# A change to a kernel

A Trainium2 kernel in raw Bass. Each change is traced through the code before it is run; then its result is given, and at the end why.

## The inputs

The reference program's inputs, by name, type and shape:

~~~text
x: float32 [3125, 128]
src: int32 [100000]
dst: int32 [100000]
L0_gnn_kernel: float32 [128, 128]
L0_gnn_kernel_attention: float32 [256, 1]
L1_gnn_Wm1: float32 [256, 256]
L1_gnn_bm1: float32 [256]
L1_gnn_Wm2: float32 [256, 256]
L1_gnn_bm2: float32 [256]
L1_gnn_Wm3: float32 [256, 128]
L1_gnn_bm3: float32 [128]
L1_gnn_Wn1: float32 [256, 256]
L1_gnn_bn1: float32 [256]
L1_gnn_Wn2: float32 [256, 128]
L1_gnn_bn2: float32 [128]
~~~

## The kernel

This version passes the check below. Parts that the changes do not touch are left out, as marked.

~~~python
import concourse.bass as bass
from concourse import mybir
from contextlib import ExitStack
import math
P = 128
N = 3125
D = 128
H = 256
E = 100000
NBLK, BLK = 25, 125
TILES = 784
QROWS, QTILES = 112, 7
# ... lines 13 to 18 left out
WIN = 25
SBLK, SW = 5, 625
WM = WIN * SBLK
# ... lines 22 to 24 left out
NWIN = N // WIN
WPB = BLK // WIN
# ... lines 27 to 37 left out
BPT = 4
TURNS_A = (NBLK - 1) // BPT
BANK_BLKS = 3
CH = -(-NBLK // BANK_BLKS)
# ... lines 42 to 75 left out
        self.sem = ctx.enter_context(nc.semaphore(name))
        self.n = 0
    def inc(self, instruction, by=1):
# ... lines 79 to 81 left out
def index_tables(nc, src, dst, x, w0, att, T, scr_tile, scr_dst, scr_win, scr_pass, scr_eye, table_b):
    with ExitStack() as ctx:
        def sb(name, shape, dt):
            return ctx.enter_context(nc.sbuf_tensor(name, shape, dt))
# ... lines 86 to 118 left out
        zpad = sb("zpad", [NPAD - N, 3 * H], bf16)
# ... lines 120 to 160 left out
        def _(pool):
            pool.memset(onesf[:, :], 1.0).then_inc(iota_done, 1)
            pool.wait_ge(iota_done, 1)
            pool.affine_select(out=T.ident[:, :], in_=onesf[:, :], compare_op=ALU.is_equal, fill=0.0, base=0,
# ... lines 165 to 170 left out
            for out, pattern, base, mult in ((up1[:, :], [[1, TILES]], 1, 0), (down[:, :], [[-1, TILES]], TILES, 0),
                                             (edge[:, :], [[WIN, 2]], 0, WIN),
                                             (steps[:, :], [[GW, STEPS]], 0, 0)):
                pool.iota(out, pattern, base=base, channel_multiplier=mult,
# ... lines 175 to 181 left out
        def _(sp):
# ... lines 183 to 199 left out
            sp.dma_start(mmb[:, :, :], scr_tile.rearrange("c (o t) -> o c t", o=1).broadcast_to([P, 2, TILES])).then_inc(range_back, 16)
# ... lines 201 to 210 left out
            with nc.allow_non_contiguous_dma(reason="a few hundred words"):
                sp.dma_start(scr_win.rearrange("(q c) -> q c", c=1), wtabi[0:NWIN, :], allow_slow_non_contiguous=True).then_inc(windows_out, 16)
# ... lines 213 to 216 left out
            sp.dma_start(T.win_tab[0:1, 0:NWIN], scr_win.rearrange("(o n) -> o n", o=1)).then_inc(tables_back, 16)
            sp.wait_ge(tables_out, 32)
            sp.dma_start(base_all[:, :], scr_pass[1:2, :].broadcast_to([P, GROUPS])).then_inc(tables_back, 16)
# ... lines 220 to 225 left out
        def _(dve):
            def step(ins):
                dve.wait_ge(step_done.sem, step_done.inc(ins))
# ... lines 229 to 231 left out
            step(dve.memset(T.win_tab[:, NWIN:NWIN + WPB], 0))
# ... lines 233 to 241 left out
            step(dve.tensor_scalar(e_blk[:, :], keys[:, 2, :], 1678.0, None, ALU.mult))
            step(dve.tensor_single_scalar(e_blk[:, :], e_blk[:, :], 20, ALU.logical_shift_right))
            step(dve.tensor_copy(blkf[:, :], e_blk[:, :]))
            dve.scalar_tensor_tensor(keys[:, 1, :], blkf[:, :], -float(SW), keys[:, 2, :], ALU.mult, ALU.add).then_inc(keys_ready, 1)
            dve.scalar_tensor_tensor(keys[:, 0, :], keys[:, 3, :], float(SBLK), blkf[:, :], ALU.mult, ALU.add).then_inc(keys_ready, 1)
# ... lines 247 to 249 left out
            step(dve.scalar_tensor_tensor(junk[:, :], mmb[:, 0, :], edge[:, 1:2], up1[:, :], ALU.is_lt, ALU.mult))
            step(dve.tensor_reduce(best[:, 1:2], junk[:, :], AX.X, ALU.max))
            step(dve.scalar_tensor_tensor(junk[:, :], mmb[:, 1, :], edge[:, 0:1], down[:, :], ALU.is_ge, ALU.mult))
            step(dve.tensor_reduce(best[:, 0:1], junk[:, :], AX.X, ALU.max))
            step(dve.tensor_scalar(wtab[:, 0:1], best[:, 0:1], -1.0, float(TILES), ALU.mult, ALU.add))
# ... lines 255 to 257 left out
            step(dve.scalar_tensor_tensor(wtab[:, 0:1], wtab[:, 0:1], float(PACK), wtab[:, 1:2], ALU.mult, ALU.add))
# ... lines 259 to 262 left out
            step(dve.tensor_tensor(gspan[:, :], gbt[:, 1, :], gbt[:, 0, :], ALU.subtract))
# ... lines 264 to 272 left out
            dve.tensor_scalar(a1b[:, :], onesf[:, :], wk[:, D:D + 1], None, ALU.mult).then_inc(a1b_ready, 1)
# ... lines 274 to 279 left out
            step(dve.tensor_tensor(T.edge_keys[:, 3, 0:TILES].rearrange("p (g k) -> p g k", k=GT),
                                   T.edge_keys[:, 3, 0:TILES].rearrange("p (g k) -> p g k", k=GT),
                                   base_all[:, :].rearrange("p (g o) -> p g o", o=1).broadcast_to([P, GROUPS, GT]), ALU.subtract))
            step(dve.tensor_scalar(T.neg_base[:, :], base_all[:, :], -1.0, None, ALU.mult))
        @block.tensor
        def _(pe):
            pe.wait_ge(iota_done, 2)
            pe.wait_ge(w_in, 32)
            pe.transpose(psT[0][:, 0:P], w_sb[:, :], T.ident[:, :]).then_inc(k_turned, 1)
            pe.wait_ge(x_in, 32)
            for b in range(NBLK):
                if b >= 3:
                    pe.wait_ge(x_copied, b - 2)
                pe.transpose(psT[1 + b % 3][:, 0:BLK], T.x1[:, b, :], T.ident[0:BLK, 0:BLK]).then_inc(x_turned, 1)
# ... lines 294 to 297 left out
            for k in range(QTILES):
                if k >= KB:
                    pe.wait_ge(keys_read, k - KB + 1)
                for c in range(4):
                    last = pe.transpose(psK[k % KB][:, c * QROWS:(c + 1) * QROWS], keys[:, c, k * P:(k + 1) * P], T.ident[0:QROWS, 0:QROWS])
# ... lines 303 to 317 left out
        def _(act):
            act.wait_ge(k_turned, 1)
            act.activation(wT[:, :], psT[0][:, 0:P], ACT.Copy).then_inc(k_copied, 1)
            act.activation(wk[:, 0:D], w_sb[:, :], ACT.Copy).then_inc(wk_ready, 1)
            for b in range(NBLK):
                act.wait_ge(x_turned, b + 1)
                act.activation(xT[:, b * BLK:(b + 1) * BLK], psT[1 + b % 3][:, 0:BLK], ACT.Copy).then_inc(x_copied, 1)
                if b == 3:
                    act.wait_ge(ka_done, 1)
                    act.activation(wk[:, D:D + 2], psT[0][:, 256:258], ACT.Copy).then_inc(wk_ready, 1)
            for k in range(ACT_TILES):
                act.wait_ge(keys_turned, k + 1)
                act.activation(T.edge_keys[:, :, 0:TILES].rearrange("p c (q k) -> p c q k", k=QTILES)[:, :, :, k],
                               psK[k % KB][:, 0:4 * QROWS].rearrange("p (c q) -> p c q", c=4), ACT.Copy).then_inc(keys_read, 1)
            for b in range(NBLK):
                act.wait_ge(h_done, b + 1)
                act.activation(T.hx[:, b + 1, :], psT[b % 4][0:BLK, 0:D + 2], ACT.Copy).then_inc(h_copied, 1)
            for c in range(7):
                n0, n1 = c * 512, min(N, (c + 1) * 512)
                act.wait_ge(s1_done, c + 1)
                act.activation(T.s1r[:, n0:n1], psT[c % 4][:, 0:n1 - n0], ACT.Copy).then_inc(s1_copied, 1)
            act.activation(T.s2_low[:, :], T.hx[:, 1:NBLK + 1, D + 1], ACT.Copy, bias=CLIP, scale=SLOPE)
            act.activation(T.s2_up[:, :], T.hx[:, 1:NBLK + 1, D + 1], ACT.Copy, bias=CLIP)
            act.activation(T.hx[:, :, D:D + 1], onesf[0:BLK, 0:NBLK + 1].rearrange("p (b o) -> p b o", o=1), ACT.Copy)
def attention(nc, T, scr_eye, wm1, bm1, table_a, table_b):
    with ExitStack() as ctx:
        def sb(name, shape, dt, align=32):
            return ctx.enter_context(nc.sbuf_tensor(name, shape, dt, align_bytes=align))
        def sem(name):
            return ctx.enter_context(nc.semaphore(name))
# ... lines 348 to 350 left out
        xn = T.x1
# ... lines 352 to 365 left out
        psC = [ctx.enter_context(nc.psum_tensor(f"psC{i}", [P, 2, 512], fp32)) for i in range(2)]
        psO = [ctx.enter_context(nc.psum_tensor(f"psO{i}", [P, 512], fp32)) for i in range(2)]
        psX = ctx.enter_context(nc.psum_tensor("psX", [P, 512], fp32))
        psD = ctx.enter_context(nc.psum_tensor("psD", [P, 512], fp32))
        counts = cnt[:, :, :].rearrange("p s (k n) -> p s k n", k=SBLK)
        banks = [psO[0], psO[1], psX, psD]
        NB = 3
        PAIRS = -(-NBLK // 2)
        DM = 4
        DCUTS = -(-WIN // DM)
        ones = sb("ones_t", [WIN, P], fp32)
        mask = sb("mask", [P, WIN], fp32)
        node_has = sb("node_has", [WIN, NWIN], fp32)
        node_inv = sb("node_inv", [WIN, NWIN], fp32)
        spread = pr[0:WIN, 2, :].rearrange("p (m w) -> p m w", m=WIN)
        a_st = pr[:, 3, 0:NB * 2 * H].rearrange("p (s b h) -> p s b h", s=NB, b=2)
        rest = pr[:, 3, NB * 2 * H:2 * NB * 2 * H].rearrange("p (s b h) -> p s b h", s=NB, b=2)
        b_st = cnt[0:BLK, 1, 0:NB * 3 * H].bitcast(bf16).rearrange("p (s b c h) -> p s b c h", s=NB, b=2, c=3)
        w = cnt[:, 1, NB * 3 * H:NB * 3 * H + 2 * H]
        b1 = cnt[:, 1, NB * 3 * H + 2 * H:NB * 3 * H + 3 * H]
# ... lines 386 to 394 left out
        keys_shifted = sem("keys_shifted")
        ring_free = sem("ring_free")
        window_summed = sem("window_summed")
        bank_read = sem("bank_read")
        stage_out = [sem(f"stage_out{i}") for i in range(STAGES)]
        sp_order = sem("sp_order_a")
        pool_order = sem("pool_order_a")
        low_ready = sem("low_ready")
        leaky_ready = sem("leaky_ready")
        exp_ready = sem("exp_ready")
        prob_ready = sem("prob_ready")
        chunk_done = sem("chunk_done")
        chunk_added = sem("chunk_added")
        loaded = sem("loaded_t")
        mask_ready = sem("mask_ready")
        nodes_summed = sem("nodes_summed")
        spread_ready = sem("spread_ready")
        edges_summed = sem("edges_summed")
# ... lines 413 to 418 stand in the diff
        ab_done = sem("ab_done")
        a_ready = sem("a_ready")
        part_ready = [sem(f"part_ready{i}") for i in range(3)]
        rest_ready = [sem(f"rest_ready{i}") for i in range(2)]
        a_out = [sem(f"a_out{i}") for i in range(NB)]
        b_out = [sem(f"b_out{i}") for i in range(NB)]
        chain = Counted(ctx, nc, "chain_a")
        block = ctx.enter_context(nc.Block())
        def chunk(c):
            return list(range(c * BANK_BLKS, min(NBLK, (c + 1) * BANK_BLKS)))
        def pair(g):
            return list(range(2 * g, min(NBLK, 2 * g + 2)))
        def pairs_of(c):
            return [g for g in range(PAIRS) if 0 <= c < CH and pair(g)[-1] // BANK_BLKS == c]
        def some_nodes(c):
            return c * DM, min(WIN, (c + 1) * DM)
        def chunks_at(v, u):
            in_pair = (v % 2) * WPB + u
            start = sum(BANKS_AT[:in_pair])
            return range(start, start + BANKS_AT[in_pair]) if v >= 0 else ()
        def blocks(eng, body):
            for v in range(-1, TURNS_A * BPT):
                body(0, v)
        def window_loads(eng, tag):
            regs = [eng.alloc_register(f"{tag}_win{i}") for i in range(WPB)]
            def load(t, v, a, z):
                eng.reg_load(regs[a % WPB:a % WPB + z - a], T.win_tab[0:1, bass.ds(t * (BPT * WPB) + (v + 1) * WPB + a, z - a)])
            def tiles(u):
                packed = eng.snap(regs[u], min_val=1, max_val=PACK * TILES)
                first = eng.snap(packed >> 10, min_val=0, max_val=TILES - 1)
                end = eng.snap(packed & (PACK - 1), min_val=1, max_val=TILES)
                return first, end
            return load, tiles
        def windows(eng, tag, head, tile, after):
            turn = eng.alloc_register(f"{tag}_turn")
            stop = eng.alloc_register(f"{tag}_stop")
            eng.reg_mov(turn, 1)
# ... lines 456 to 475 left out
        def _(sp):
            for s in range(STAGES):
                sp.sem_inc(stage_out[s], 32)
            def body(t, v):
                for u in range(WPB):
# ... lines 481 to 486 left out
                    sp.dma_start(counts[u * WIN:u * WIN + ROWS_A, (v + 1) % 2, :, 0:SW], stage[0:ROWS_A * SBLK, w % STAGES, 0:SW]).then_inc(stage_out[w % STAGES], 16)
                    sp.dma_start(counts[u * WIN + ROWS_A:(u + 1) * WIN, (v + 1) % 2, :, 0:SW], stage[ROWS_A * SBLK:WM, w % STAGES, 0:SW]).then_inc(stage_out[w % STAGES], 16)
# ... lines 489 to 491 left out
            sp.dma_start(b1, bm1.rearrange("(o h) -> o h", o=1).broadcast_to([P, H])).then_inc(loaded, 16)
            for g in range(PAIRS):
                blks = pair(g)
                rows = slice(blks[0] * BLK, (blks[-1] + 1) * BLK)
                sp.wait_ge(a_ready, g + 1)
                for p0, p1 in ROW_PARTS:
                    sp.dma_start(table_a[rows, :].rearrange("(b p) h -> p b h", p=BLK)[p0:p1, :, :], a_st[p0:p1, g % NB, 0:len(blks), :]).then_inc(a_out[g % NB], 16)
                sp.wait_ge(part_ready[2], g + 1)
                for p0, p1 in ROW_PARTS:
                    sp.dma_start(table_b[rows, :].rearrange("(b p) h -> p b h", p=BLK)[p0:p1, :, :],
                                 b_st[p0:p1, g % NB, 0:len(blks), :, :].rearrange("p b c h -> p b (c h)")).then_inc(b_out[g % NB], 16)
# ... lines 503 to 507 left out
        def _(pool):
# ... lines 509 to 514 left out
            def pick():
                pool.memset(ones[:, :], 1.0).then_inc(mask_ready, 1)
                pool.memset(mask[:, :], 1.0).then_inc(mask_ready, 1)
                pool.wait_ge(mask_ready, 2)
                pool.affine_select(out=mask[:, :], in_=mask[:, :], compare_op=ALU.is_ge, fill=0.0, base=0,
                                   pattern=[[-SBLK, WIN]], channel_multiplier=1).then_inc(mask_ready, 1)
                pool.wait_ge(mask_ready, 3)
                pool.affine_select(out=mask[:, :], in_=mask[:, :], compare_op=ALU.is_ge, fill=0.0, base=SBLK - 1,
                                   pattern=[[SBLK, WIN]], channel_multiplier=-1).then_inc(mask_ready, 1)
# ... lines 524 to 526 left out
                pool.tensor_copy(row_at[:, w % ROWS_AT, :], T.edge_keys[:, 1, bass.ds(first, GATHERED)]).then_inc(row_ready, 1)
            pool.reg_load(regs[0:1], T.win_tab[0:1, 0:1])
            rows_of(0, 0)
            def body(t, v):
                made = t * (BPT * WPB) + (v + 1) * WPB + 1
                pool.reg_load(regs[1:WPB], T.win_tab[0:1, bass.ds(made, WPB - 1)])
                pool.reg_load(regs[0:1], T.win_tab[0:1, bass.ds(made + WPB - 1, 1)])
                for u in range(WPB):
                    w = (v + 1) * WPB + u
                    pool.wait_ge(row_ready, t * (BPT * WPB) + w + 1)
                    pool.wait_ge(head_free, t * (BPT * WPB) + w + 1)
                    pool.sem_inc(pool_order, 1)
                    for s in range(GATHERED):
                        pool.indirect_dma_start(head_n[:, w % HEADS, s, :], None, scr_eye,
                                                bass.IndirectOffsetOnAxis(ap=row_at[:, w % ROWS_AT, s:s + 1], axis=0)).then_inc(gathered[w % HEADS][s], 16)
                    rows_of(w + 1, u + 1)
                    if v == -1 and u == 1:
                        clear()
                    if v == 0 and u == 0:
                        pick()
            blocks(pool, body)
            pool.wait_ge(chunk_done, CH + TURNS_A * 2 * CH)
            pool.wait_ge(spread_ready, 4)
            pool.tensor_tensor(spread, node_inv[:, :].rearrange("p (o w) -> p o w", o=1).broadcast_to([WIN, WIN, NWIN]),
                               T.ident[0:WIN, 0:WIN].rearrange("p (m o) -> p m o", o=1).broadcast_to([WIN, WIN, NWIN]), ALU.mult).then_inc(spread_ready, 1)
            for g in range(PAIRS):
                s, i = g % NB, len(pair(g))
                pool.wait_ge(part_ready[1], g + 1)
                pool.tensor_tensor(rest[:, s, 0:i, :], rest[:, s, 0:i, :], b_st[:, s, 0:i, 1, :], ALU.subtract).then_inc(rest_ready[1], 1)
        @block.tensor
        def _(pe):
            pe.sem_inc(head_free, HEADS)
            pe.sem_inc(window_summed, HEADS)
            pe.sem_inc(ring_free, RING)
            pe.sem_inc(chunk_done, CH)
            def sum_chunk(t, v, c):
                n = (v // 2) * CH + c
                if c in (0, CUT_CH):
                    pe.wait_ge(prob_ready, (t * BPT + 2 * (v // 2)) * 2 + (5 if c == 0 else 6))
                pe.wait_ge(chunk_added, t * (2 * CH) + n + (1 if t == 0 else 1 + len(banks) - 2))
                bank = banks[n % len(banks)] if t == 0 else psO[n % 2]
                first = (v // 2) * 2
                for a, b in enumerate(chunk(c)):
                    for k in range(2):
                        last = pe.matmul(bank[0:BLK, a * W2:(a + 1) * W2], pr[:, (first + k) % PR, b * BLK:(b + 1) * BLK],
                                         hx[:, bass.ds(t * BPT + first + k, 1), 0:W2].rearrange("p o w -> p (o w)"), start=(k == 0), stop=(k == 1))
                last.then_inc(chunk_done, 1)
            def head(t, v, u, first):
                w = (v + 1) * WPB + u
                bank = psC[w % 2]
# ... lines 577 to 580 left out
                for s in range(GATHERED):
                    pe.wait_ge(gathered[w % HEADS][s], 16 * (w // HEADS) + 16)
                    for k in range(2):
                        last = pe.matmul(bank[0:WME, k, 0:HALF], head_m[:, w % HEADS, :, s], head_n[:, w % HEADS, s, k * HALF:(k + 1) * HALF],
                                         start=(s == 0), stop=True, skip_group_check=True)
                last.then_inc(head_free, 1)
            def tile(n, now, slot, t, v, u):
                bank = psC[((v + 1) * WPB + u) % 2]
# ... lines 589 to 591 left out
                for ap in (rows[0], *[c[0] for c in cols], *rows[1:], *[c[1] for c in cols]):
                    pe.lower_ap(ap)
                pe.wait_ge(ring_ready, now)
                for s in range(TPT):
                    for k in range(2):
                        last = pe.matmul(bank[0:WME, k, 0:HALF], rows[s], cols[s][k], start=False, stop=True, skip_group_check=True)
                last.then_inc(ring_free, 1)
            def after(t, v, u):
                w = (v + 1) * WPB + u
                pe.wait_ge(third_ready, t * (BPT * WPB) + w + 2)
                for k in range(2):
                    last = pe.matmul(psC[w % 2][0:WME, k, 0:HALF], head_m[:, w % HEADS, :, GATHERED], third_n[:, w % HEADS, k * HALF:(k + 1) * HALF],
                                     start=False, stop=True, skip_group_check=True)
                last.then_inc(window_summed, 1)
            blocks(pe, windows(pe, "pe", head, tile, after))
            pe.wait_ge(mask_ready, 4)
            pe.wait_ge(bank_read, NWIN + 2)
            pe.wait_ge(chunk_added, 2 * TURNS_A * CH + len(banks))
            pe.matmul(psD[0:WIN, 0:NWIN], mask[0:WM, :], T.edges_of[0:WM, :], start=True, stop=True).then_inc(nodes_summed, 1)
            for c in range(2):
                sum_chunk(TURNS_A, 0, c)
            pe.wait_ge(loaded, 32)
            for c in range(CH):
                if c + 2 < CH:
                    sum_chunk(TURNS_A, 0, c + 2)
                pe.wait_ge(rows_ready, c + 1)
                if c >= 1:
                    pe.wait_ge(x_copied, c)
                for a, b in enumerate(chunk(c)):
                    last = pe.transpose(psX[:, a * BLK:(a + 1) * BLK], xn[:, b, :], T.ident[0:BLK, 0:BLK])
                last.then_inc(x_turned, 1)
                pe.wait_ge(x_copied, c + 1)
                for g in pairs_of(c):
# ... lines 625 to 633 stand in the diff
                    if c == 0:
                        pe.wait_ge(spread_ready, 5)
                    else:
                        pe.wait_ge(edges_read, c)
                    pe.matmul(psD[:, 0:(z - a) * NWIN], ones[:, :], spread[:, a:z, :].rearrange("p m w -> p (m w)"),
                              start=True, stop=True).then_inc(edges_summed, 1)
        @block.scalar
        def _(act):
            act.sem_inc(bank_read, 2)
            regs = [act.alloc_register(f"act_win{i}") for i in range(WPB)]
            def apart_of(u, made):
                third = act.snap(act.snap(regs[u], min_val=0, max_val=PACK * TILES) >> 10, min_val=0, max_val=TILES - 1) + GATHERED
                act.wait_ge(third_ready, made + 1)
                act.activation(apart[:, :], T.iota_n[:, :], ACT.Square, bias=T.edge_keys[:, 1, bass.ds(third, 1)], scale=-1.0).then_inc(apart_ready, 1)
            def third_hot(w, made):
                act.wait_ge(apart_ready, made + 1)
                act.activation(third_n[:, w % HEADS, :], apart[:, :], ACT.Relu, bias=1.0, scale=-1.0).then_inc(third_ready, 1)
            def exp(b):
                slot = pr[:, (b + 1) % PR, :]
                act.wait_ge(leaky_ready, (b + 1) * 2)
                act.activation(slot, slot, ACT.Exp, bias=centre[:, 0:1]).then_inc(exp_ready, 1)
            act.reg_load(regs[0:2], T.win_tab[0:1, 0:2])
            act.sem_inc(third_ready, 1)
            for w in range(2):
                apart_of(w, w)
                third_hot(w, w)
            def body(t, v):
                slot = pr[:, (v + 2) % PR, :]
                b = t * BPT + v + 1
                made = (v + 1) * WPB + 2
                act.reg_load(regs, T.win_tab[0:1, bass.ds(made, WPB)])
                for u in range(WPB):
                    w = (v + 1) * WPB + u
                    apart_of(u, made + u)
                    act.wait_ge(window_summed, t * (BPT * WPB) + w + 1 + HEADS)
                    act.wait_ge(stage_out[w % STAGES], 32 * (w // STAGES) + 32)
                    act.activation(stage[0:WME, w % STAGES, 0:SWE].rearrange("p (k n) -> p k n", k=2), psC[w % 2][0:WME, :, 0:HALF], ACT.Copy,
                                   accum_out=T.edges_of[0:WME, bass.ds(t * (BPT * WPB) + w, 1)]).then_inc(bank_read, 1)
                    third_hot(w + 2, made + u)
                    if u == EXP_AT and v >= 0:
                        exp(v)
                    if u == LOW_AT:
                        if v >= 0:
                            act.wait_ge(chunk_done, t * (2 * CH) + (v // 2) * CH + CH)
                        else:
                            act.wait_ge(centre_ready, 1)
                        act.activation(slot, s1r[0:BLK, :], ACT.Relu, bias=T.s2_low[:, bass.ds(b, 1)], scale=SLOPE).then_inc(low_ready, 1)
            blocks(act, body)
            exp(NBLK - 1)
            for c in range(CH + 3):
                if 2 <= c <= DCUTS + 1:
                    a, z = some_nodes(c - 2)
                    act.wait_ge(edges_summed, c - 1)
                    act.activation(T.inv.rearrange("p (w m) -> p m w", m=WIN)[:, a:z, :],
                                   psD[:, 0:(z - a) * NWIN].rearrange("p (m w) -> p m w", w=NWIN), ACT.Copy).then_inc(edges_read, 1)
                for g in pairs_of(c - 3):
                    s, i = g % NB, len(pair(g))
                    act.wait_ge(rest_ready[1], g + 1)
                    act.activation(b_st[:, s, 0:i, 2, :], rest[:, s, 0:i, :], ACT.Copy).then_inc(part_ready[2], 1)
                if c < CH:
                    bs = slice(chunk(c)[0], chunk(c)[-1] + 1)
# ... lines 695 to 700 stand in the diff
                for g in pairs_of(c - 2):
                    s, i = g % NB, len(pair(g))
                    act.wait_ge(rest_ready[0], g + 1)
                    act.activation(b_st[:, s, 0:i, 1, :], rest[:, s, 0:i, :], ACT.Copy).then_inc(part_ready[1], 1)
                for g in pairs_of(c - 1):
                    s, i = g % NB, len(pair(g))
# ... lines 707 to 713 stand in the diff
                dve.wait_ge(chain.sem, chain.inc(ins))
            dve.memset(centre[:, :], -CLIP).then_inc(centre_ready, 1)
            dve.sem_inc(chunk_added, len(banks))
            dve.tensor_copy(block_keys[:, 0, :], T.row_keys[:, :]).then_inc(keys_shifted, 1)
            def add_chunk(t, v, c):
                n = (v // 2) * CH + c
                blks = chunk(c)
                dve.wait_ge(chunk_done, t * (2 * CH) + n + 1 + CH)
                part = acc[:, blks[0]:blks[-1] + 1, :]
                bank = banks[n % len(banks)] if t == 0 else psO[n % 2]
                dve.tensor_tensor(part, bank[0:BLK, 0:len(blks) * W2].rearrange("p (b w) -> p b w", w=W2),
                                  part, ALU.add).then_inc(chunk_added, 1)
            def leaky(t, v, part):
                cols = slice(*PROB_CUTS[part])
                slot = pr[:, (v + 2) % PR, cols]
                if part == 0:
                    dve.wait_ge(low_ready, t * BPT + v + 2)
                dve.scalar_tensor_tensor(slot, s1r[0:BLK, cols], T.s2_up[:, bass.ds(t * BPT + v + 1, 1)], slot, ALU.add, ALU.max).then_inc(leaky_ready, 1)
            def weigh(t, v, part):
                ks = (slice(0, CUT_S), slice(CUT_S, SBLK))[part]
                slot = pr[:, (v + 1) % PR, slice(*PROB_CUTS[part])].rearrange("p (k n) -> p k n", n=SW)
# ... lines 735 to 739 left out
                dve.scalar_tensor_tensor(slot, slot, CEIL, counts[0:BLK, v % 2, ks, 0:SW], ALU.min, ALU.mult).then_inc(prob_ready, 1)
            def shift_keys(v):
                dve.tensor_scalar(block_keys[:, (v + 2) % 2, :], block_keys[:, (v + 1) % 2, :], -float(WM * WPB), None, ALU.add).then_inc(keys_shifted, 1)
            def row_keys_at(n, v):
                keys = block_keys[:, (v + 1) % 2, bass.ds(n, TPT)].rearrange("p (o s) -> p o s", o=1)
                return keys.broadcast_to([P, WME, TPT])
# ... lines 746 to 778 left out
            dve.tensor_scalar(node_has[:, :], psD[0:WIN, 0:NWIN], 1.0, None, ALU.min).then_inc(spread_ready, 1)
            dve.tensor_scalar(node_inv[:, :], psD[0:WIN, 0:NWIN], 1.0, None, ALU.max).then_inc(spread_ready, 1)
            dve.wait_ge(spread_ready, 2)
            dve.reciprocal(node_inv[:, :], node_inv[:, :]).then_inc(spread_ready, 1)
            dve.wait_ge(spread_ready, 3)
            dve.tensor_tensor(node_inv[:, :], node_inv[:, :], node_has[:, :], ALU.mult).then_inc(spread_ready, 1)
            for part in range(2):
                weigh(TURNS_A, 0, part)
            def sums(c):
                add_chunk(TURNS_A, 0, c)
                dve.wait_ge(chunk_added, 2 * TURNS_A * CH + c + 1 + len(banks))
                blks = chunk(c)
                den = T.den[:, blks[0]:blks[-1] + 1]
                step(dve.tensor_scalar(den, acc[:, blks[0]:blks[-1] + 1, D], EPS_ALPHA, None, ALU.add))
                step(dve.reciprocal(den, den))
                for b in blks:
                    last = dve.scalar_tensor_tensor(xn[:, b, :], acc[:, b, 0:D], T.den[:, b:b + 1], xn[:, b, :], ALU.mult, ALU.add)
                step(last)
                for b in blks:
                    last = dve.bn_stats(T.stats[:, b, :], xn[:, b, :])
                step(last)
                for b in blks:
# ... lines 801 to 830 stand in the diff
    CB = 4
    def __init__(self, nc, ctx, T, out, ps1, ps2, psA):
        def sb(name, shape, dt):
            return ctx.enter_context(nc.sbuf_tensor(name, shape, dt))
        def sem(name):
            return ctx.enter_context(nc.semaphore(name))
        self.T, self.out = T, out
        self.cuts = [(a * BLK, min(NBLK, a + self.CB) * BLK) for a in range(0, NBLK, self.CB)]
        CW = self.CB * BLK
        self.has = sb("has", [P, 2, CW], fp32)
        self.msg = sb("msg", [D, 2, CW], fp32)
        self.u1 = sb("u1", [P, 2, 2, CW], fp32)
        self.psU = [ps1[i][k] for i in range(2) for k in range(2)]
        self.psM = [bank[:, :, :].rearrange("p t h -> p (t h)") for bank in ps2]
        self.psV = psA
        self.mean_ready = sem("mean_ready")
        self.has_ready = sem("has_ready")
        self.msg_done = sem("msg_done")
# ... lines 849 to 856 left out
        self.rows_ready = sem("rows_ready")
        self.out_done = sem("out_done")
        self.chain = Counted(ctx, nc, "chain_u")
    def sync(self, sp):
        T = self.T
        rows = self.out.rearrange("(b n) f -> n b f", b=NBLK)
        for c, (a, z) in enumerate(self.cuts):
            sp.wait_ge(self.rows_ready, c + 1)
# ... lines 865 to 867 left out
    def tensor(self, pe):
        T, cuts, psM, psU, psV, msg, u1 = self.T, self.cuts, self.psM, self.psU, self.psV, self.msg, self.u1
        CUTS = len(cuts)
        for c in range(CUTS + 2):
# ... lines 872 to 879 left out
            if 1 <= c <= CUTS:
                a, z = cuts[c - 1]
                for m in range(2):
# ... lines 883 to 885 left out
                    pe.matmul(psU[n % 4][:, 0:z - a], T.wa[:, 0, m * P:(m + 1) * P], T.x1T[:, a:z], start=True, stop=False)
# ... lines 887 to 898 left out
    def scalar(self, act):
        T, cuts = self.T, self.cuts
        CUTS = len(cuts)
        for c in range(CUTS + 2):
            if c < CUTS:
                a, z = cuts[c]
                for m in range(2):
# ... lines 906 to 909 left out
                    act.activation(self.u1[:, c % 2, m, 0:z - a], self.psU[n % 4][:, 0:z - a], ACT.Relu, bias=T.ba[:, m:m + 1]).then_inc(self.u1_ready, 1)
            if c >= 2:
                a, z = cuts[c - 2]
                act.wait_ge(self.var_ready, c - 1)
                act.activation(T.std[:, a // BLK:z // BLK], T.den[:, a // BLK:z // BLK], ACT.Sqrt).then_inc(self.std_ready, 1)
    def vector(self, dve):
        T, cuts, psM, psV = self.T, self.cuts, self.psM, self.psV
        CUTS = len(cuts)
        def step(ins):
            dve.wait_ge(self.chain.sem, self.chain.inc(ins))
        for c in range(CUTS + 4):
            if c < CUTS:
                a, z = cuts[c]
                for k in range(2):
                    last = dve.tensor_tensor(T.agg[:, k, a:z], T.agg[:, k, a:z], T.inv[:, a:z], ALU.mult)
# ... lines 925 to 927 left out
                dve.tensor_scalar(self.has[:, c % 2, 0:z - a], T.inv[:, a:z], 0.0, None, ALU.is_gt).then_inc(self.has_ready, 1)
                bs = slice(a // BLK, z // BLK)
                dve.scalar_tensor_tensor(T.x1[:, bs, :], T.x1[:, bs, :], 2.0,
                                         T.bb[0:BLK, :].rearrange("p (o f) -> p o f", o=1).broadcast_to([BLK, z // BLK - a // BLK, D]),
                                         ALU.mult, ALU.add).then_inc(self.doubled, 1)
            if 1 <= c <= CUTS:
# ... lines 934 to 938 left out
                dve.scalar_tensor_tensor(self.msg[:, (c - 1) % 2, 0:z - a], self.has[:, (c - 1) % 2, 0:z - a], T.b3[:, 0:1], psM[(c - 1) % 2][:, 0:z - a],
                                         ALU.mult, ALU.add).then_inc(self.msg_ready, 1)
            if c >= 4:
                a, z = cuts[c - 4]
                bs = slice(a // BLK, z // BLK)
                dve.wait_ge(self.std_ready, c - 3)
                step(dve.reciprocal(T.den[:, bs], T.std[:, bs]))
                for b in range(a // BLK, z // BLK):
                    last = dve.tensor_scalar(T.x1[:, b, :], T.x1[:, b, :], T.mv[:, b, 0:1], T.den[:, b:b + 1], ALU.subtract, ALU.mult)
                last.then_inc(self.rows_ready, 1)
            if 3 <= c <= CUTS + 2:
                a, z = cuts[c - 3]
                bs = slice(a // BLK, z // BLK)
# ... lines 952 to 959 left out
                for b in range(a // BLK, z // BLK):
                    last = dve.bn_aggr(T.mv[:, b, :], T.stats[:, b, :])
                step(last)
                dve.tensor_scalar(T.den[:, bs], T.mv[:, bs, 1], EPS_LN, None, ALU.add).then_inc(self.var_ready, 1)
def messages(nc, T, wm2, bm2, table_a, table_b, scr_dst, bm3, wm3, bn1, wn1, wn2, bn2, out):
    with ExitStack() as ctx:
        def sb(name, shape, dt):
            return ctx.enter_context(nc.sbuf_tensor(name, shape, dt))
        def sem(name):
            return ctx.enter_context(nc.semaphore(name))
        BR = 65
        w = sb("wm2_sb", [P, 2, H], fp32)
        w_hi = sb("wm2_hi", [P, 2, H], f32r)
        w_lo = sb("wm2_lo", [P, 2, H], f32r)
        bias = sb("bias", [BR, 2, H], fp32)
        bias_p = sb("bias_p", [BR, 3, 2, H], bf16)
        bias_b = sb("bias_b", [BR, 2, H], bf16)
        ones_b = sb("ones_b", [BR, P], bf16)
        bias_f = sb("bias_f", [P, 2, H], fp32)
# ... lines 979 to 981 left out
        ga = sb("ga", [P, GUN, GT, H], fp32)
        bw = sb("bw", [P, GUN, H], bf16)
# ... lines 984 to 988 left out
        h2 = [sb(f"h2_{k}", [P, 2, GT, H], bf16) for k in range(3)]
        rest1 = sb("rest1", [P, 2, GT, H], fp32)
        ps1 = [[ctx.enter_context(nc.psum_tensor(f"ps1_{i}{k}", [P, GE], fp32)) for k in range(2)] for i in range(2)]
        ps2 = [ctx.enter_context(nc.psum_tensor(f"ps2_{i}", [P, 2, H], fp32)) for i in range(2)]
# ... lines 993 to 1010 left out
        rest_ready = sem("rest_ready_m")
# ... lines 1012 to 1022 left out
        update = Update(nc, ctx, T, out, ps1, ps2, psA)
# ... lines 1024 to 1038 left out
        def _(sp):
            sp.dma_start(w[:, :, :], wm2.rearrange("(c f) h -> f c h", c=2)).then_inc(loaded, 16)
            for c in range(2):
                sp.dma_start(bias[:, c, :], bm2.rearrange("(o h) -> o h", o=1).broadcast_to([BR, H])).then_inc(loaded, 16)
            for c in range(2):
                sp.dma_start(bias_f[:, c, :], bm2.rearrange("(o h) -> o h", o=1).broadcast_to([P, H])).then_inc(bias_in, 16)
# ... lines 1045 to 1050 left out
            sp.dma_start(T.bb[:, :], bn2.rearrange("(o h) -> o h", o=1).broadcast_to([P, D])).then_inc(later_in, 16)
            regs = [sp.alloc_register(f"sp_base{u}") for u in range(GUN)]
            def body(n, i, first, last):
                sp.reg_load(regs, T.base_i[0:1, bass.ds(i, GUN)])
                for u in range(GUN):
# ... lines 1056 to 1059 left out
                    sp.dma_start(dstb[0:GWM, u, :], scr_dst.rearrange("(o e) -> o e", o=1)[:, bass.ds((i + u) * GE, GE)].broadcast_to([GWM, GE])).then_inc(dst_in[u], 16)
# ... lines 1061 to 1090 left out
        def _(pe):
# ... lines 1092 to 1095 left out
            def hidden1(n, u):
# ... lines 1097 to 1100 left out
                for k in range(2):
                    bank = ps1[u % 2][k]
                    pe.matmul(bank[:, :], bw[0:GWM, s, k * P:(k + 1) * P], hot_t[0:GWM, s, :], start=True, stop=True, skip_group_check=True)
                    for t in range(GT):
                        if k == 0:
                            pe.wait_ge(gathered[s][t], (n if u < GUN else n + GUN) * 4 + 16)
                        last = pe.matmul(bank[:, t * P:(t + 1) * P], ga[:, s, t, k * P:(k + 1) * P], T.ident[:, :],
                                         is_transpose=True, start=False, stop=True, skip_group_check=True)
                    last.then_inc(h1_summed, 1)
            def bias_rows(q):
                return pe.matmul(ps2[q][:, :, :].rearrange("p t h -> p (t h)"), ones_b[:, :], bias_b[:, :, :].rearrange("p t h -> p (t h)"),
                                 start=True, stop=True, skip_group_check=True)
            bias_rows(1).then_inc(seeded, 1)
            def hidden2(n, u):
                pe.wait_ge(rest_ready, (n + u) * 2 + 1)
                bias_rows(0)
                pe.wait_ge(hi_ready, (n + u) * 2 + 2)
                for q in range(2):
# ... lines 1119 to 1121 left out
                    for t in tiles:
                        for k in range(2):
                            hi = h1_hi[:, u % 2, k, t * P:(t + 1) * P]
                            pe.matmul(ps2[q][:, t % 2, :], hi, w_hi[:, k, :], start=False, stop=True, skip_group_check=True)
                            pe.matmul(ps2[q][:, t % 2, :], hi, w_lo[:, k, :], start=False, stop=True, skip_group_check=True)
                    if q == 0:
                        pe.wait_ge(lo_ready, (n + u) * 2 + 6)
                    for t in tiles:
                        for k in range(2):
                            last = pe.matmul(ps2[q][:, t % 2, :], h1_lo[:, u % 2, k, t * P:(t + 1) * P], w_hi[:, k, :],
                                             start=False, stop=True, skip_group_check=True)
                    last.then_inc(h2_summed, 1)
            def aggregate(n, u):
# ... lines 1135 to 1137 left out
                for t in range(GT):
                    for c in range(3):
                        for k in range(2):
                            last = pe.matmul(bank[:, k, :], h2[c][:, u % 2, t, k * P:(k + 1) * P], hot_e[:, u % GUN, t, :],
                                             start=(t == 0 and c == 0 and k == 0), stop=True, skip_group_check=True)
# ... lines 1143 to 1159 left out
        def _(act):
            act.sem_inc(h2_summed, 4)
            act.sem_inc(agg_summed, 2)
            def indices(i, u):
                act.activation(idx[:, u, :], T.edge_keys[:, 2, bass.ds((i + u) * GT, GT)], ACT.Copy).then_inc(idx_ready, 1)
# ... lines 1165 to 1172 left out
            def part2(n, u, q):
                act.wait_ge(rest_ready, (n + u) * 2 + q + 3)
                act.activation(h2[1][:, u % 2, 2 * q:2 * q + 2, :], rest1[:, u % 2, 2 * q:2 * q + 2, :], ACT.Copy).then_inc(part2_ready, 1)
            def seed(n, u):
                act.wait_ge(rest_ready, (n + u) * 2 + 4)
                act.activation(ps2[1][:, :, :], bias_f[:, :, :], ACT.Copy).then_inc(seeded, 1)
            def start(n):
                for u in range(GUN):
                    act.activation(idx[:, u, :], T.edge_keys[:, 2, u * GT:(u + 1) * GT], ACT.Copy).then_inc(idx_ready, 1)
                high(n, 0)
            agg_flat = T.agg[:, :, :].rearrange("p k n -> p (k n)")
            act.activation(agg_flat, T.ident[:, 0:1].broadcast_to([P, 2 * NPAD]), ACT.Copy, scale=0.0).then_inc(agg_cleared, 1)
# ... lines 1185 to 1202 left out
        def _(dve):
            def step(ins):
                dve.wait_ge(chain.sem, chain.inc(ins))
# ... lines 1206 to 1210 left out
            dve.tensor_scalar(third[:, :], third_i[:, :], 21846.0, None, ALU.mult).then_inc(setup_done, 1)
            dve.wait_ge(split_done, 1)
            dve.tensor_tensor(w_lo[:, :, :], w[:, :, :], w_hi[:, :, :].bitcast(fp32), ALU.subtract).then_inc(split_done, 1)
            dve.wait_ge(bias_ready, 2)
            for k in range(3):
                row = slice(32 * k, 32 * k + 1)
                step(dve.tensor_copy(bias_p[:, k, :, :], bias[:, :, :]))
                dve.tensor_copy(bias_b[row, :, :], bias_p[row, k, :, :]).then_inc(bias_ready, 1)
                step(dve.tensor_tensor(bias[:, :, :], bias[:, :, :], bias_p[:, k, :, :], ALU.subtract))
# ... lines 1220 to 1227 left out
            dve.sem_inc(rest_ready, 2)
# ... lines 1229 to 1231 left out
            def one_hots(n, i, u):
# ... lines 1233 to 1236 left out
                dve.tensor_tensor(hot_e[:, s, :, :], T.iota_n[:, 0:GW].rearrange("p (o w) -> p o w", o=1).broadcast_to([P, GT, GW]),
                                  T.edge_keys[:, 3, bass.ds((i + u) * GT, GT)].rearrange("p (t o) -> p t o", o=1).broadcast_to([P, GT, GW]),
                                  ALU.is_equal).then_inc(hot_ready, 1)
            def low(n, u):
                for k in range(2):
                    dve.wait_ge(hi_ready, (n + u) * 2 + 1 + k)
                    dve.scalar_tensor_tensor(h1_lo[:, u % 2, k, :], ps1[u % 2][k][:, :], 0.0, h1_hi[:, u % 2, k, :].bitcast(fp32),
                                             ALU.max, ALU.subtract).then_inc(lo_ready, 1)
            def rest(n, u, q):
                dve.wait_ge(part1_ready, (n + u) * 2 + q + 1)
                dve.scalar_tensor_tensor(rest1[:, u % 2, 2 * q:2 * q + 2, :], ps2[q][:, :, :], 0.0, h2[0][:, u % 2, 2 * q:2 * q + 2, :],
                                         ALU.max, ALU.subtract).then_inc(rest_ready, 1)
            def part3(n, u, q):
                dve.wait_ge(part2_ready, (n + u) * 2 + q + 1)
                dve.tensor_tensor(h2[2][:, u % 2, 2 * q:2 * q + 2, :], rest1[:, u % 2, 2 * q:2 * q + 2, :], h2[1][:, u % 2, 2 * q:2 * q + 2, :],
                                  ALU.subtract).then_inc(part3_ready, 1)
# ... lines 1253 to 1256 left out
            def body(n, i, first, last):
# ... lines 1258 to 1267 left out
                for u in range(GUN):
# ... lines 1269 to 1271 left out
                    rest(n, u, 0)
                    rest(n, u, 1)
# ... lines 1274 to 1298 left out
def gnn_kernel(nc, x, src, dst, w0, att, wm1, bm1, wm2, bm2, wm3, bm3, wn1, bn1, wn2, bn2, out):
# ... lines 1300 to 1303 left out
    scr_win = dram("scr_win", (NWIN,), i32)
    scr_pass = dram("scr_pass", (2, GROUPS), fp32)
    scr_eye = dram("scr_eye", (SW, SWP), bf16)
    table_a = dram("table_a", (N, H), fp32)
    table_b = dram("table_b", (NPAD, 3 * H), bf16)
    with ExitStack() as ctx:
        def sb(name, shape, dt):
            return ctx.enter_context(nc.sbuf_tensor(name, shape, dt))
        T = Tables()
        T.edge_keys = sb("edge_keys", [P, 4, KEYS], fp32)
        T.iota_n = sb("iota_n", [P, SW + 1], i16)
        T.win_tab = sb("win_tab", [1, NWIN + WPB], i32)
        T.base_row = sb("base_row", [1, GROUPS], fp32)
        T.base_i = sb("base_i", [1, GROUPS], i32)
        T.neg_base = sb("neg_base", [P, GROUPS], fp32)
        T.passes_f = sb("passes_f", [1, 1], fp32)
        T.passes_i = sb("passes_i", [1, 1], i32)
        T.edges_of = sb("edges_of", [P, NWIN], fp32)
        T.ident = sb("ident", [P, P], fp32)
        T.x1 = sb("x1", [BLK, NBLK, D], fp32)
        T.den = sb("den", [BLK, NBLK], fp32)
        T.std = sb("std", [BLK, NBLK], fp32)
        T.stats = sb("stats", [BLK, NBLK, 6], fp32)
        T.mv = sb("mv", [BLK, NBLK, 2], fp32)
        T.x1T = sb("x1T", [D, N], fp32)
        T.hx_inv = sb("hx_inv", [P, N + 2 * (D + 2)], fp32)
        T.inv = T.hx_inv[:, 0:N]
        with ExitStack() as early:
            def sb_early(name, shape, dt):
                return early.enter_context(nc.sbuf_tensor(name, shape, dt))
# ... lines 1334 to 1336 left out
            T.s1r = T.x1T
# ... lines 1338 to 1341 left out
        T.agg = sb("agg", [P, 2, NPAD], fp32)
        T.w3 = sb("w3_u", [P, 2, D], fp32)
        T.b3 = sb("b3_u", [D, 1], fp32)
        T.wa = sb("wa_u", [P, 2, H], fp32)
        T.ba = sb("ba_u", [P, 2], fp32)
        T.wb = sb("wb_u", [P, 2, D], fp32)
        T.bb = sb("bb_u", [P, D], fp32)
# ... lines 1349 to 1365 left out
~~~

## The check

Each version is built for the chip and then run in the instruction-level simulator with its race detector on. The run must end, and the outputs must be finite and agree with the reference within bounds. A version can fail by a data race, a semaphore race, a deadlock, NaN or inf, wrong values, a read of memory that it has not written, or a refusal by the build. The simulator fills memory that was never written with NaN and refuses most reads of bytes that still belong to an earlier tile.

## Change 1, to the kernel above

~~~diff
--- before.py
+++ after.py
@@ -413,6 +413,7 @@
         edges_read = sem("edges_read")
         var_ready = sem("var_ready_a")
         std_ready = sem("std_ready_a")
+        factors_ready = sem("factors_ready_a")
         rows_ready = sem("rows_ready_a")
         x_turned = sem("x_turned_t")
         x_copied = sem("x_copied_t")
@@ -625,9 +626,7 @@
                     if g >= 2:
                         pe.wait_ge(rest_ready[0], g - 1)
                     for i, b in enumerate(pair(g)):
-                        for h in range(2):
-                            last = pe.matmul(psC[g % 2][0:BLK, h, i * H:(i + 1) * H], T.x1T[:, b * BLK:(b + 1) * BLK], w[:, h * H:(h + 1) * H],
-                                             start=True, stop=True, skip_group_check=True)
+                        last = pe.matmul(psC[g % 2][0:BLK, i, :], T.x1T[:, b * BLK:(b + 1) * BLK], w[:, :], start=True, stop=True, skip_group_check=True)
                     last.then_inc(ab_done, 1)
                 if c < DCUTS:
                     a, z = some_nodes(c)
@@ -695,6 +694,10 @@
                     act.wait_ge(var_ready, c + 1)
                     act.activation(T.std[:, bs], T.den[:, bs], ACT.Sqrt).then_inc(std_ready, 1)
                 if 1 <= c <= CH:
+                    act.wait_ge(factors_ready, c)
+                    for b in chunk(c - 1):
+                        last = act.activation(xn[:, b, :], xn[:, b, :], ACT.Identity, bias=T.std[:, b:b + 1], scale=T.den[:, b:b + 1])
+                    last.then_inc(rows_ready, 1)
                     a, z = chunk(c - 1)[0] * BLK, (chunk(c - 1)[-1] + 1) * BLK
                     act.wait_ge(x_turned, c)
                     act.activation(T.x1T[:, a:z], psX[:, 0:z - a], ACT.Copy).then_inc(x_copied, 1)
@@ -707,7 +710,7 @@
                     act.wait_ge(ab_done, g + 1)
                     if g >= NB:
                         act.wait_ge(b_out[s], 32 * (g // NB))
-                    act.activation(b_st[:, s, 0:i, 0, :], psC[g % 2][0:BLK, 1, 0:i * H].rearrange("p (b h) -> p b h", h=H), ACT.Copy).then_inc(part_ready[0], 1)
+                    act.activation(b_st[:, s, 0:i, 0, :], psC[g % 2][0:BLK, 0:i, H:2 * H], ACT.Copy).then_inc(part_ready[0], 1)
         @block.vector
         def _(dve):
             def step(ins):
@@ -801,30 +804,28 @@
                     last = dve.bn_aggr(T.mv[:, b, :], T.stats[:, b, :])
                 step(last)
                 dve.tensor_scalar(den, T.mv[:, blks[0]:blks[-1] + 1, 1], EPS_LN, None, ALU.add).then_inc(var_ready, 1)
-            def normalise(c):
+            def factors(c):
                 blks = chunk(c)
                 dve.wait_ge(std_ready, c + 1)
-                den = T.den[:, blks[0]:blks[-1] + 1]
-                step(dve.reciprocal(den, T.std[:, blks[0]:blks[-1] + 1]))
-                for b in blks:
-                    last = dve.tensor_scalar(xn[:, b, :], xn[:, b, :], T.mv[:, b, 0:1], T.den[:, b:b + 1], ALU.subtract, ALU.mult)
-                last.then_inc(rows_ready, 1)
+                bs = slice(blks[0], blks[-1] + 1)
+                step(dve.reciprocal(T.den[:, bs], T.std[:, bs]))
+                dve.scalar_tensor_tensor(T.std[:, bs], T.mv[:, bs, 0], -1.0, T.den[:, bs], ALU.mult, ALU.mult).then_inc(factors_ready, 1)
             def tables(g):
                 s, i = g % NB, len(pair(g))
                 dve.wait_ge(ab_done, g + 1)
                 if g >= NB:
                     dve.wait_ge(a_out[s], 32 * (g // NB))
-                dve.tensor_tensor(a_st[:, s, 0:i, :], psC[g % 2][0:BLK, 0, 0:i * H].rearrange("p (b h) -> p b h", h=H),
+                dve.tensor_tensor(a_st[:, s, 0:i, :], psC[g % 2][0:BLK, 0:i, 0:H],
                                   b1[0:BLK, :].rearrange("p (o h) -> p o h", o=1).broadcast_to([BLK, i, H]), ALU.add).then_inc(a_ready, 1)
                 dve.wait_ge(part_ready[0], g + 1)
                 if g >= NB:
                     dve.wait_ge(part_ready[2], g - NB + 1)
-                dve.tensor_tensor(rest[:, s, 0:i, :], psC[g % 2][0:BLK, 1, 0:i * H].rearrange("p (b h) -> p b h", h=H), b_st[:, s, 0:i, 0, :], ALU.subtract).then_inc(rest_ready[0], 1)
+                dve.tensor_tensor(rest[:, s, 0:i, :], psC[g % 2][0:BLK, 0:i, H:2 * H], b_st[:, s, 0:i, 0, :], ALU.subtract).then_inc(rest_ready[0], 1)
             for c in range(CH + 2):
                 if c < CH:
                     sums(c)
                 if 1 <= c <= CH:
-                    normalise(c - 1)
+                    factors(c - 1)
                 for g in pairs_of(c - 2):
                     tables(g)
 class Update:
~~~

### Trace

1. The hunks, in order.
- Hunk 1 adds the semaphore `factors_ready`.
- Hunk 2 (TensorE) replaces two matmuls per block by one: output `psC[g % 2][0:BLK, i, :]`, moving operand `w[:, :]`.
- Hunk 3 (ScalarE) adds a wait on `factors_ready`, three `Identity` activations in place on `xn` with bias `T.std`, scale `T.den`, and takes over the `rows_ready` increment.
- Hunk 4 (ScalarE) reads `psC[g % 2][0:BLK, 0:i, H:2 * H]` into `b_st`.
- Hunk 5 (VectorE) turns `normalise` into `factors`: writes `T.den`, then `T.std`, increments `factors_ready`.
- Hunk 5 also moves the two `psC` reads of `tables` to `0:i, 0:H` and `0:i, H:2 * H`, and renames the call.

2. Constants. CH = ceil(25/3) = 9, chunks [0,1,2] to [24]. PAIRS = 13, DCUTS = 7. `pairs_of`: c=0 gives g=0; c=1 gives 1, 2; c=2 gives 3; c=8 gives 12.

3. The new matmul. `psC` is `[P, 2, 512]` fp32, two banks of 2 KiB. `w` is 2·H = 512 columns wide, so each matmul writes 512 fp32 into bank `i`, exactly one bank. It has `start=True` and accumulates nothing. Columns 0:256 carry `w[:, 0:H]`, columns 256:512 carry `w[:, H:2H]`. The readers take `0:H` for `a_st` and `H:2 * H` for `b_st` and `rest`, shape [125, i, 256]. For g=12, i=1 and only bank 0 is written and read. Shapes and values agree.

4. Arithmetic of the normalisation. `den` = 1/std, then `T.std` = mean·(−1)·`den`. The activation computes x·`den` + (−mean·`den`) = (x − mean)/std, the old value up to rounding. Scale and bias are `[125,1]` fp32 SBUF pointers, a legal form. `T.std` is written by Sqrt before `reciprocal` (`std_ready`), and the overwrite follows `step(dve.reciprocal(...))`. The activations wait `factors_ready >= c`, one increment per chunk: 1 at c=1, 9 at c=9. The last VectorE read of `xn` for that chunk, `bn_stats`, is closed by `step(last)` before that increment.

5. Can the moved `rows_ready` deadlock? ScalarE at trip c needs `var_ready` c+1 (from `sums(c)`) and `factors_ready` c (from `factors(c-1)`, which needs `std_ready` c, issued on ScalarE trip c−1). `sums(c)` needs TensorE's `sum_chunk(c)`, issued on trip c−2 before the `rows_ready` wait. TensorE trip c waits `rows_ready` c+1, given on ScalarE trip c+1 ahead of `x_turned`. The waits at the top of ScalarE trip c: `edges_summed` c−1 comes from TensorE trip c−2; `rest_ready[1]` for `pairs_of(c - 3)` needs `part_ready[1]` from ScalarE trip c−1. VectorE `tables(g)` on trip c needs `part_ready[0]` from ScalarE trip c−1, and for g=3 (trip 4) `part_ready[2]` 1 from the top of ScalarE trip 3. Every wait points to an earlier trip or an earlier line. No cycle. `rows_ready` sits on the last of three activations; ScalarE's queue is strict FIFO, and the count runs 1 to 9 as before.

6. Reuse of `psC`. `pe.wait_ge(rest_ready[0], g - 1)` holds pair g until the `rest` instruction of pair g−2 is complete. That instruction follows `dve.wait_ge(part_ready[0], g + 1)`, so ScalarE's read is done, and it comes after the `a_st` read in VectorE's queue. The waits on the write side are unchanged.

7. The readers of `psC` against each other. Before the change, `a_st` read bank 0 (`[0:BLK, 0, ...]`) and ScalarE read bank 1 (`[0:BLK, 1, ...]`). Now VectorE reads `psC[g % 2][0:BLK, 0:i, 0:H]` and ScalarE reads `psC[g % 2][0:BLK, 0:i, H:2 * H]`. For g=0 both touch banks 0 and 1 of `psC0`, partitions 0 to 124, all four quadrants: VectorE bytes 0 to 1023 of each bank, ScalarE bytes 1024 to 2047.

8. Is there a line that orders these two reads? ScalarE waits `act.wait_ge(ab_done, g + 1)` and, from g=3, `b_out[s]`. It never waits on `a_ready`. VectorE waits `dve.wait_ge(ab_done, g + 1)` and, from g=3, `a_out[s]`. Its `dve.wait_ge(part_ready[0], g + 1)` stands after the `a_st` instruction and guards only the `rest` read.

9. An indirect order, run for g=0. ScalarE copies on its trip 1; VectorE runs `tables(0)` on its trip 2, after `sums(2)` and `factors(1)`. `factors(1)` waits `std_ready >= 2`. That is the Sqrt of ScalarE trip 1, which stands under `if c < CH:`, ahead of the `pairs_of(c - 1)` copy. So by this wait VectorE learns only that ScalarE passed the start of trip 1. `sums(2)` waits on `chunk_done` from `sum_chunk(TURNS_A, 0, 2)`, issued at the top of TensorE trip 0, before any ScalarE copy. In the other direction, the copy depends on `factors_ready` 1, `var_ready` 2 and `ab_done` 1, all of which precede `tables(0)`. Neither read is ordered before the other, and both are released by the same `ab_done` = 1.

10. Middle and last trips. For g=1 (ScalarE trip 2, VectorE trip 3): `factors(2)` waits `std_ready` 3, the Sqrt of trip 2, again ahead of the copy. For g=3 the extra waits `a_out[0]` and `b_out[0]` concern pair 0's stores. For g=12 both engines read bank 0 of `psC0` after `ab_done` 13; VectorE trip 10 has no `sums` or `factors`. The gap is the same on each pair.

11. Do two reads at disjoint columns count? The Trainium skill, PSUM — Partial Sum Buffer, states that two different engines on one bank and quadrant at once raise a collision error, a ScalarE read against a VectorE read included, whether or not they touch the same bytes, and that PSUM is to be guarded by bank and quadrant, not by address. The old layout kept the two unordered readers in separate banks; the new layout puts them in the same ones. The `rest` read stays ordered behind ScalarE by `part_ready[0]`.

12. Remaining places. One added semaphore and no added memory; lines that allocate others are left out, and the growth is one. `T.std` holds −mean/std afterwards, and `Update.scalar` rewrites it with Sqrt before `Update.vector` reads it.

13. Weighing. Build, values and waits close cleanly in steps 3 to 6. The one open fault is the pair of unordered reads of `psC` banks by ScalarE and VectorE, missing on every schedule from g=0 on. The forecast is a PSUM bank conflict reported as a data race at the first pair, on `psC0`.

Verdict before the run: it fails with a data race (chance of passing: 10 in 100).

### Result

The version failed with a data race.

~~~text
PsumBankConflict: PSUM bank conflict (core 0): Activation READ(psC0) and the earlier DVE READ(psC0) both use PSUM bank 0, partitions 0-31, and nothing orders them: the earlier instruction is DVE instruction #1328 and engine Activation is only synchronized with DVE instructions through #1312.
Prior Instruction I-26073 : DVE TensorTensor wait:S[ab_done]>=1 out=[dt.float32@pr_set+9375:[[12500, 125], [1, 512]]] in=[dt.float32@psC0_set:[[1024, 125], [512, 2], [1, 256]], dt.float32@cnt_set+6016:[[6400, 125], [0, 2], [1, 256]]] op=AluOpType.add  update:S[a_ready]++1
Current Instruction I-16893 : ACT Activation wait:S[ab_done]>=1 out=[dt.bfloat16@cnt_set+6400:[[12800, 125], [768, 2], [1, 256]]] in=[dt.float32@psC0_set+256:[[1024, 125], [512, 2], [1, 256]], 0, 1, 0] func=ActivationFunctionType.Copy  update:S[part_ready0]++1
~~~

## Trying a fix

Steps 7 to 9 found this. DVE instruction #1328 is the `a_st` add of `tables(0)`, and the Activation is the `b_st` copy from `psC0_set+256`; both wait only for `ab_done` >= 1, and both patterns step `[512, 2]` over both banks. Moving the existing `part_ready[0]` wait ahead of the add orders them and keeps the wide matmul.

~~~diff
--- before.py
+++ after.py
@@ -816,7 +816,7 @@
                 if g >= NB:
                     dve.wait_ge(a_out[s], 32 * (g // NB))
+                dve.wait_ge(part_ready[0], g + 1)
                 dve.tensor_tensor(a_st[:, s, 0:i, :], psC[g % 2][0:BLK, 0:i, 0:H],
                                   b1[0:BLK, :].rearrange("p (o h) -> p o h", o=1).broadcast_to([BLK, i, H]), ALU.add).then_inc(a_ready, 1)
-                dve.wait_ge(part_ready[0], g + 1)
                 if g >= NB:
                     dve.wait_ge(part_ready[2], g - NB + 1)
~~~

Both VectorE reads of pair g now follow the completed ScalarE copy, and `rest_ready[0]` still holds the matmuls of pair g+2 behind all three reads. The new risk is a cycle through `a_ready`. ScalarE's copy needs only `ab_done` and, from g=3, stores of pair g-3, whose `a_ready` came earlier, so none closes. No count or memory changes. A second fault hidden behind the first, in the in-place normalisation, remains possible but none shows in the printed lines. Chance of passing: 91 in 100.

The patched version passed the check.

The run confirms that the moved wait orders the two reads on every pair and closes no cycle; the patched version was not run on a chip. It cures the fault and keeps the change whole. It gives up the overlap of the `a_st` add with ScalarE's copy of the same pair. The forecast's "needs only `ab_done`" is too narrow: the copy also stands behind earlier ScalarE waits, such as `act.wait_ge(factors_ready, c)`.

## Why change 1 failed

The rule comes from the Trainium skill, PSUM — Partial Sum Buffer: two engines may not use one bank and quadrant at once, reads at disjoint columns included. The original kernel had the same waits; its layout protected it, with the add on bank 0 and the copy on bank 1. A run on a chip would be harmed whenever the two reads overlap in time: the same page reports a collision error and mostly wrong data for colliding readers.

The trace in hindsight. The forecast was right. Steps 7 and 8 decided it, and step 11 supplied the rule. The sentence of step 5 that every wait points to an earlier trip or line is too loose: as the same step says, TensorE trip c waits for `rows_ready` from ScalarE trip c+1. The three activations of steps 1 and 5 hold for the first eight chunks only; chunk [24] has one, which carries the increment itself. The patched version keeps the 512-column matmul, the `Identity` activations with two pointer operands, `factors` and the moved `rows_ready`, so its pass supports steps 3 to 6 and step 12 on these. The gap on later pairs (step 10) was not seen in the failing run, since the check stopped at pair 0; the moved wait covers each pair.

To carry over. When matmul outputs are merged or laid out anew in PSUM, list for each reader and writer the banks and quadrants it now touches, and check that two engines sharing one are ordered by a semaphore, even when both only read and their columns are disjoint.
